# A change to a kernel

A Trainium2 kernel in raw Bass. Each change is traced through the code before it is run; then its result is given, and at the end why.

## The inputs

From the reference program:

~~~python
kernel_name = 'mk_perceiver_d1_seqx_r2_d4f21a'
~~~

The reference program's inputs, by name, type and shape:

~~~text
x: float32 [1, 512, 512]
ctx_768: float32 [1, 8192, 384]
L0_xattn_Wq: float32 [512, 512]
L0_xattn_bq: float32 [512]
L0_xattn_Wk: float32 [384, 512]
L0_xattn_bk: float32 [512]
L0_xattn_Wv: float32 [384, 512]
L0_xattn_bv: float32 [512]
L0_xattn_Wo: float32 [512, 512]
L0_xattn_bo: float32 [512]
L0_attn_Wq: float32 [512, 512]
L0_attn_Wk: float32 [512, 512]
L0_attn_Wv: float32 [512, 512]
L0_attn_Wo: float32 [512, 512]
L0_ffn_gate_w: float32 [512, 8]
L0_ffn_gate_b: float32 [8]
L0_ffn_w1: float32 [8, 512, 2048]
L0_ffn_b1: float32 [8, 2048]
L0_ffn_w2: float32 [8, 2048, 512]
L0_ffn_b2: float32 [8, 512]
~~~

## The kernel

This version passes the check below. Parts that the changes do not touch are left out, as marked.

~~~python
import numpy as np
import concourse.bass as bass
from concourse import mybir
from contextlib import ExitStack
F32 = mybir.dt.float32
F32R = mybir.dt.float32r
I32 = mybir.dt.int32
ALU = mybir.AluOpType
ACT = mybir.ActivationFunctionType
AX = mybir.AxisListType
P = 128
T, C, CK = 512, 512, 384
N = 8192
H, D = 16, 32
NT = T // P
NC = C // P
NK = CK // P
G, HG = NC, P // D
EPS = 1e-5
E, HID = 8, 2048
KB = 512
NB = N // KB
CB = KB // P
U = G * CB
RING = 8
WARM = 34
SP = 3
def bank(ps, i, n=512):
    return ps[:, i * 512:i * 512 + n]
def next_place(nc):
    return (nc.sbuf_base + 31) // 32 * 32
class Stage:
    pass
class LayerNorm:
    def __init__(self, s, ctx, name="ln"):
        nc = s.nc
        self.ps, self.eps, self.ident = s.ps, s.eps, s.ident
        self.stats, self.mv, self.std, self.rstd = \
            [ctx.enter_context(nc.sbuf_tensor(name + "_" + n, shape, F32))
             for n, shape in (("stats", [P, NT, 6]), ("mv", [P, NT, 2]), ("std", [P, NT]), ("rstd", [P, NT]))]
        (self.stats_done, self.mv_done, self.std_done, self.rstd_done, self.xn_done, self.turned, self.dve_kept,
         self.act_kept) = \
            [ctx.enter_context(nc.semaphore(name + "_" + n))
             for n in ("stats_done", "mv_done", "std_done", "rstd_done", "xn_done", "turned", "dve_kept", "act_kept")]
    def vector_moments(self, dve, before, src, tile=None):
        tiles = range(NT) if tile is None else (tile,)
        for t in tiles:
            dve.bn_stats(self.stats[:, t, :], src[:, t, :]).then_inc(self.stats_done, 1)
        for t in tiles:
            dve.wait_ge(self.stats_done, before * NT + t + 1)
            dve.bn_aggr(self.mv[:, t, :], self.stats[:, t, :]).then_inc(self.mv_done, 1)
# ... lines 52 to 60 stand in the diff
                              ALU.subtract, ALU.mult).then_inc(self.xn_done, 1)
    def tensor_turn(self, pe, before, src):
        for t in range(NT):
            pe.wait_ge(self.xn_done, before * NT + t + 1)
            for k in range(NC):
                last = pe.transpose(self.ps[:, k * 512 + t * P:k * 512 + t * P + P], src[:, t, k * P:k * P + P],
                                    self.ident[:, :])
                if t == NT - 1:
                    last.then_inc(self.turned, 1)
    def vector_keep(self, dve, before, dst):
        for k in range(0, NC, 2):
            dve.wait_ge(self.turned, before * NC + k + 1)
            dve.tensor_copy(dst[:, k, :], bank(self.ps, k)).then_inc(self.dve_kept, 1)
    def scalar_keep(self, act, before, dst):
        for k in range(1, NC, 2):
            act.wait_ge(self.turned, before * NC + k + 1)
            act.copy(dst[:, k, :], bank(self.ps, k)).then_inc(self.act_kept, 1)
    def wait_kept(self, eng, before):
        eng.wait_ge(self.dve_kept, (before + 1) * NC // 2)
        eng.wait_ge(self.act_kept, (before + 1) * NC // 2)
def cross_attention(s, d, wide, oacc, x1):
    nc, ps = s.nc, s.ps
    outer = ExitStack()
    with outer:
        def sb(ctx, name, shape, dt=F32):
            return ctx.enter_context(nc.sbuf_tensor(name, shape, dt))
        def sem(ctx, name):
            return ctx.enter_context(nc.semaphore(name))
        qs = wide[:, :, :].rearrange("p (j g) t -> p j g t", j=HG)
        qf = x1
        wk = [sb(outer, f"wk_{x}", [P, NK, C], F32R) for x in "hl"]
        wv = [sb(outer, f"wv_{x}", [P, NK, C], F32R) for x in "hl"]
        dacc_at = next_place(nc)
        dacc = sb(outer, "den_acc", [P, G, HG, T])
        ctxT = d["ctxT"].rearrange("(k p) n -> p k n", p=P)
        with ExitStack() as ctx:
            ks = sb(ctx, "k_stack", [P, 2, HG, KB], F32R)
            khl = sb(ctx, "k_split", [P, 2, KB], F32R)
            early = sb(ctx, "early", [P, 2])
            vb = sb(ctx, "v", [P, CB, G, P])
            ch = [sb(ctx, f"ctx_h{i}", [P, NK, KB], F32R) for i in range(2)]
            cl_at = next_place(nc)
            cl = [sb(ctx, f"ctx_l{i}", [P, NK, KB], F32R) for i in range(2)]
            pr_at = next_place(nc)
            pr = [sb(ctx, f"probs{i}", [P, HG, T]) for i in range(RING - 1)] + [x1]
            names = ("ctx_loaded", "ch_done", "cl_done", "v_made", "k_made", "v_kept", "kh_kept", "kl_kept",
                     "sa_ready", "sb_ready", "ea_done", "eb_done", "pv_done", "o_kept", "den_added")
            (ctx_loaded, ch_done, cl_done, v_made, k_made, v_kept, kh_kept, kl_kept,
             sa_ready, sb_ready, ea_done, eb_done, pv_done, o_kept, den_added) = \
                [sem(ctx, n) for n in names]
            k_stacked = [sem(ctx, f"k_stacked{g}") for g in range(G)]
            names = ("x_in", "ctx0_in", "wv_in", "wk_in", "wq_in_q_out", "small_in", "consts", "w_high", "w_low",
                     "q_done", "q_copied", "q_split", "q_stacked_pool", "q_stacked_first",
                     "q_stacked_second", "ident_in")
            (x_in, ctx0_in, wv_in, wk_in, wq_in_q_out, small_in, consts, w_high, w_low,
             q_done, q_copied, q_split, q_stacked_pool, q_stacked_first, q_stacked_second, ident_in) = \
# ... lines 117 to 120 left out
            x, xn = [at(n, [P, NT, C], s.wide_at + i * size) for i, n in enumerate(("x_in", "xn1"))]
# ... lines 122 to 131 left out
            with nc.Block() as block:
# ... lines 133 to 151 left out
                def stack_q(eng, g, n, done):
                    eng.wait_ge(q_split, g + n)
                    for j in range(HG):
                        for half in range(2):
                            src = (qh, ql)[half][g // 2][D * j:D * j + D, g % 2:g % 2 + n, :].bitcast(F32)
                            eng.dma_start(qs[64 * half:64 * half + 64, j, g:g + n, :].bitcast(F32)
                                          .rearrange("p g t -> p (g t)"),
                                          src.rearrange("p g t -> p (g t)").unsqueeze(1).broadcast_to([D, 2, n * T]))\
                               .then_inc(done, 16)
                @block.sync
                def _(sp):
                    def load(b, par):
                        sp.wait_ge(k_made, b * G - G)
                        src = ctxT[:, :, bass.ds(b * KB, KB)]
                        sp.dma_start(craw[par], src).then_inc(ctx_loaded, 16)
# ... lines 167 to 195 left out
                def _(pool):
                    pool.memset(s.eps[:, :], EPS).then_inc(consts, 1)
                    pool.memset(s.ones[:, :], 1.0).then_inc(consts, 1)
                    pool.wait_ge(s.ln.xn_done, NT)
# ... lines 200 to 219 left out
                def _(pe):
# ... lines 221 to 280 left out
                    s.ln.tensor_turn(pe, 0, xn)
                    pe.wait_ge(wq_in_q_out, 16)
                    s.ln.wait_kept(pe, 0)
# ... lines 284 to 337 left out
                def _(act):
# ... lines 339 to 346 left out
                    def keep_kh(b, g):
# ... lines 348 to 351 left out
                        act.activation(k_halves(m)[:, 0, :], bank(ps, 7), ACT.Identity,
                                       bias=s.bk[:, g:g + 1]).then_inc(kh_kept, 1)
# ... lines 354 to 365 left out
                    act.activation(early[:, 0:1], s.eps[:, :], ACT.Sqrt)
                    s.ln.scalar_roots(act, 0)
# ... lines 368 to 372 left out
                    s.ln.scalar_keep(act, 0, xnT)
                    act.wait_ge(wv_in, 16)
                    act.copy(wv[0][:, :, :], wv_raw).then_inc(w_high, 1)
                    act.activation(early[:, 1:2], s.eps[:, :], ACT.Exp)
# ... lines 377 to 418 left out
                def _(dve):
# ... lines 420 to 434 left out
                    s.ln.vector_moments(dve, 0, x)
                    s.ln.vector_normalise(dve, 0, x, xn)
# ... lines 437 to 439 left out
                    s.ln.vector_keep(dve, 0, xnT)
# ... lines 441 to 499 left out
def general_keys_values(s, d, kT_d, v_d, even):
    nc, ps = s.nc, s.ps
    with ExitStack() as ctx:
        def sb(name, shape, dt=F32):
            return ctx.enter_context(nc.sbuf_tensor(name, shape, dt))
# ... lines 505 to 512 left out
        with nc.Block() as block:
# ... lines 514 to 544 left out
            def _(act):
                with act.Fori(0, NB) as b:
                    act.wait_ge(stored, b * 32 + 32)
                    for g in range(G):
                        act.wait_ge(k_made, b * G + g + 1)
                        act.activation(kb[:, g, :], bank(ps, g), ACT.Identity, bias=s.bk[:, g:g + 1])\
# ... lines 551 to 558 left out
def general_heads(s, d, kT_d, v_d, even, oacc):
# ... lines 560 to 563 left out
    with ExitStack() as ctx:
        def sb(name, shape, dt=F32):
            return ctx.enter_context(nc.sbuf_tensor(name, shape, dt))
# ... lines 567 to 580 left out
        with nc.Block() as block:
# ... lines 582 to 632 left out
            def _(act):
                with act.Fori(0, H) as h:
                    with act.Fori(0, NT) as t:
                        r = h * NT + t
                        act.wait_ge(max_done, r + 1)
                        act.activation(sc[:, :], sc[:, :], ACT.Exp, bias=nmx[:, 0:1], accum_out=den[:, 0:1])\
                           .then_inc(e_done, 1)
            @block.vector
            def _(dve):
                dve.memset(flag[:, :], 1.0).then_inc(step, 1)
                with dve.Fori(0, H) as h:
                    with dve.Fori(0, NT) as t:
# ... lines 645 to 659 left out
                        then(6, dve.reciprocal(rden[:, :], den[:, :]))
# ... lines 661 to 683 left out
def sums(act, s, layer, g, junk, den, rden, junk_free):
    at = (layer * G + g) * 3
    for i, src in enumerate((den, rden)):
        if 2 * g + i:
            act.wait_ge(junk_free, 2 * g + i)
        act.activation(junk[:, :], src, ACT.Copy, accum_out=s.sums[:, at + i:at + i + 1]).then_inc(junk_free, 1)
# ... lines 690 to 693 left out
def test_and_output(s, d, oacc, dacc, x_out):
    nc, ps = s.nc, s.ps
    with ExitStack() as ctx:
        def sb(name, shape, dt=F32):
            return ctx.enter_context(nc.sbuf_tensor(name, shape, dt))
        def sem(name):
            return ctx.enter_context(nc.semaphore(name))
# ... lines 701 to 715 left out
        with nc.Block() as block:
# ... lines 717 to 757 left out
            def _(dve):
                for g in range(G):
                    dve.wait_ge(den_made, g + 1)
                    dve.reciprocal(rden[:, g, :], bank(ps, g)).then_inc(rec_done, 1)
                    dve.wait_ge(rec_done, g + 1)
                    divide(dve, s, 0, g, on[:, g, :], oacc[:, g, :], rden[:, g, :]).then_inc(div_done, 1)
                for t in range(NT):
# ... lines 765 to 768 left out
                    s.ln.vector_moments(dve, 1, x_out, t)
            @block.scalar
            def _(act):
                act.activation(junk[:, 0:1], s.eps[:, :], ACT.Sqrt).then_inc(root_ready, 1)
                act.wait_ge(root_ready, 1)
                for g in range(G):
                    act.wait_ge(div_done, g + 1)
                    act.activation(on[:, g, :], on[:, g, :], ACT.Identity, bias=s.bv[:, g:g + 1])\
# ... lines 777 to 781 left out
def cross_output(s, d, oacc, x_out):
    nc, ps = s.nc, s.ps
    with ExitStack() as ctx:
        def sb(name, shape, dt=F32):
            return ctx.enter_context(nc.sbuf_tensor(name, shape, dt))
# ... lines 787 to 792 left out
        with nc.Block() as block:
# ... lines 794 to 814 left out
            def _(act):
                for g in range(G):
                    act.activation(oacc[:, g, :], oacc[:, g, :], ACT.Identity, bias=s.bv[:, g:g + 1])\
# ... lines 818 to 823 left out
def self_attention(s, d, x, x_out, bad):
    nc, ps = s.nc, s.ps
    with ExitStack() as ctx:
        def sb(name, shape, dt=F32):
            return ctx.enter_context(nc.sbuf_tensor(name, shape, dt))
        def sem(name):
            return ctx.enter_context(nc.semaphore(name))
# ... lines 831 to 840 left out
        xn = sb("xn2", [P, NT, C])
# ... lines 842 to 866 left out
        def stack_q(eng, g):
            eng.wait_ge(ql_done, g + 2)
            for j in range(HG):
                for first, part, copies in ((32, qh, 2), (96, ql, 1)):
                    src = part[D * j:D * j + D, g:g + 2, :].bitcast(F32).rearrange("p g t -> p (g t)")
                    if copies > 1:
                        src = src.unsqueeze(1).broadcast_to([D, copies, 2 * T])
                    eng.dma_start(qs[first:first + D * copies, j, g:g + 2, :].bitcast(F32)
                                  .rearrange("p g t -> p (g t)"), src).then_inc(q_in[g // 2], 16)
# ... lines 876 to 884 left out
        with nc.Block() as block:
# ... lines 886 to 899 left out
            def _(pool):
# ... lines 901 to 904 left out
                pool.wait_ge(s.ln.xn_done, 2 * NT)
# ... lines 906 to 915 left out
            def _(pe):
                s.ln.tensor_turn(pe, 1, xn)
# ... lines 918 to 1000 left out
                        for m, (o, wo) in enumerate(((oTh, woh), (oTh, wol), (oTl, woh))):
                            last = pe.matmul(bank(ps, t), o[:, g, t * P:t * P + P], wo[:, g, :],
                                             start=(g == 0 and m == 0), stop=(g == G - 1 and m == 2))
                        if g == G - 1:
                            last.then_inc(y_made, 1)
                pe.wait_ge(min_done, 1)
                pe.matmul(ps[:, 4 * 512:4 * 512 + 1], s.ones[:, :], okm[:, :], start=True, stop=True)\
                  .then_inc(sum_made, 1)
            @block.vector
            def _(dve):
                s.ln.vector_normalise(dve, 1, x, xn)
                for k in range(NC):
                    dve.wait_ge(xh_kept, k + 1)
                    dve.tensor_tensor(xnT[1][:, k, :], bank(ps, k), xnT[0][:, k, :].bitcast(F32), ALU.subtract)\
                       .then_inc(xl_kept, 1)
                for g in range(G):
                    n = 2 * g + (NT if g >= 2 else 0)
                    dve.wait_ge(proj, n + 1)
                    dve.tensor_scalar(qf[:, g, :], bank(ps, 2 * g), float(D) ** -0.5, None, ALU.mult)\
                       .then_inc(q_step, 1)
                    dve.wait_ge(q_step, 2 * g + 1)
                    dve.tensor_copy(qh[:, g, :], qf[:, g, :]).then_inc(q_step, 1)
                    dve.wait_ge(q_step, 2 * g + 2)
                    dve.tensor_tensor(ql[:, g, :], qf[:, g, :], qh[:, g, :].bitcast(F32), ALU.subtract)\
                       .then_inc(ql_done, 1)
                    dve.wait_ge(k_step, g + 1)
                    dve.tensor_tensor(khl[:, 1, g, :], bank(ps, 2 * g + 1), khl[:, 0, g, :].bitcast(F32),
                                      ALU.subtract).then_inc(kl_done, 1)
                def finish(g):
                    dve.wait_ge(den_kept, g + 1)
                    if g >= 2:
                        dve.wait_ge(junk_free, g - 1)
                    dve.reciprocal(rden[g % 2][:, :], den[g % 2][:, :]).then_inc(r_done, 1)
                    dve.wait_ge(r_done, g + 1)
                    dve.wait_ge(o_made, g + 1)
                    divide(dve, s, 1, g, oT[:, g, :], bank(ps, 6), rden[g % 2][:, :]).then_inc(o_kept, 1)
                    dve.wait_ge(oh_kept, g + 1)
                    dve.tensor_tensor(oTl[:, g, :], oT[:, g, :], oTh[:, g, :].bitcast(F32), ALU.subtract)\
                       .then_inc(ol_kept, 1)
                dve.wait_ge(causal_in, 16)
                for g in range(G - 1):
                    finish(g)
                finish(G - 1)
                for t in range(NT):
                    dve.wait_ge(y_made, t + 1)
                    dve.tensor_tensor(x_out[:, t, :], x[:, t, :], bank(ps, t), ALU.add).then_inc(x_done, 1)
                    dve.wait_ge(x_done, t + 1)
                    s.ln.vector_moments(dve, 2, x_out, t)
                    if t == 0:
                        dve.wait_ge(junk_free, G)
                        dve.wait_ge(den_kept, G)
                        dve.wait_ge(o_kept, G)
                        dve.tensor_tensor(fine[:, :], s.sums[:, :], limit[:, 0, :], ALU.mult).then_inc(fine_done, 1)
                        dve.wait_ge(fine_done, 1)
                        dve.tensor_tensor(fine[:, :], fine[:, :], limit[:, 1, :], ALU.is_le).then_inc(fine_done, 1)
                        dve.wait_ge(fine_done, 2)
# ... lines 1057 to 1062 stand in the diff
                s.ln.scalar_roots(act, 1)
                act.copy(wh[0][:, :, :], w[0][:, :, :]).then_inc(wh_done, 1)
                act.copy(wh[1][:, :, :], w[1][:, :, :]).then_inc(wh_done, 1)
                for k in range(NC):
                    act.wait_ge(s.ln.turned, NC + k + 1)
                    act.copy(xnT[0][:, k, :], bank(ps, k)).then_inc(xh_kept, 1)
                act.copy(wh[2][:, :, :], w[2][:, :, :]).then_inc(wh_done, 1)
                act.activation(junk[:, 0:1], s.eps[:, :], ACT.Exp)
                for g in range(2):
                    act.wait_ge(proj, 2 * g + 2)
                    act.copy(khl[:, 0, g, :], bank(ps, 2 * g + 1)).then_inc(k_step, 1)
                for t in range(NT):
                    act.wait_ge(proj, 4 + t + 1)
                    act.copy(v[:, t, :], bank(ps, t)).then_inc(v_kept, 1)
                for g in range(2, G):
                    act.wait_ge(proj, NT + 2 * g + 2)
                    act.copy(khl[:, 0, g, :], bank(ps, 2 * g + 1)).then_inc(k_step, 1)
                def keep_den(g):
                    act.wait_ge(den_made, g + 1)
                    if g >= 2:
                        act.wait_ge(r_done, g - 1)
                    at = (G + g) * 3
                    act.activation(den[g % 2][:, :], bank(ps, 7), ACT.Copy,
                                   accum_out=s.sums[:, at:at + 1]).then_inc(den_kept, 1)
                def keep_oh(g):
                    act.wait_ge(o_kept, g + 1)
                    act.copy(oTh[:, g, :], oT[:, g, :]).then_inc(oh_kept, 1)
                def sum_reciprocal(g):
                    act.wait_ge(r_done, g + 1)
                    if g:
                        act.wait_ge(junk_free, g)
                    at = (G + g) * 3 + 1
                    act.activation(junk[:, :], rden[g % 2][:, :], ACT.Copy,
                                   accum_out=s.sums[:, at:at + 1]).then_inc(junk_free, 1)
                for h in range(H):
                    act.wait_ge(s_made, h + 1)
                    if h >= 2 * HG:
                        act.wait_ge(o_made, h // HG - 1)
                    act.activation(pr[h // HG % 2][:, h % HG, :], ps[:, 1536 * (h % 2):1536 * (h % 2) + TOT], ACT.Exp)\
                       .then_inc(e_done, 1)
                    if h == HG - 1:
                        act.copy(woh[:, :, :], w[3][:, :, :]).then_inc(wh_done, 1)
                    if h % HG == 2 and h > HG:
                        keep_den(h // HG - 1)
                    if h % HG == 1 and h > 2 * HG:
                        keep_oh(h // HG - 2)
                        sum_reciprocal(h // HG - 2)
                keep_den(G - 1)
                keep_oh(G - 2)
                sum_reciprocal(G - 2)
# ... lines 1113 to 1118 stand in the diff
        def sb(name, shape, dt=F32):
            return ctx.enter_context(nc.sbuf_tensor(name, shape, dt))
        def sem(name):
            return again(s, name)
        w = s.w
        ln = LayerNorm(s, ctx, "lng")
        w_again = sem("Gw_again")
        strip = sb("Gstrip", [P, T])
        qs = sb("Gq_stack_s", [P, HG, G, T], F32R)
        ks = sb("Gk_stack_s", [P, HG, G, T], F32R)
        v = sb("Gv_s", [P, NT, C])
        qh, ql = sb("Gqh_s", [P, G, T], F32R), sb("Gql_s", [P, G, T], F32R)
        khl = sb("Gkhl_s", [P, 2, G, T], F32R)
        early = ctx.enter_context(ExitStack())
        def eb(name, shape, dt=F32):
            return early.enter_context(nc.sbuf_tensor(name, shape, dt))
        xn_at = next_place(nc)
        xn = eb("Gxn2", [P, NT, C])
        qf = nc.alloc_sbuf_tensor_at("Gqf_s", [P, G, T], F32, offset=xn_at)
        xnT = [eb(f"GxnT2_{i}", [P, NC, T], F32R) for i in "hl"]
        wh = [eb(f"Gw{n}_high", [P, NC, C], F32R) for n in "qkv"]
        wl = [nc.alloc_sbuf_tensor_at(f"Gw{n}_low", [P, NC, C], F32R, offset=s.wide_at + 4 * i * NC * C)
              for i, n in enumerate("qkv")]
        wh_done, wl_done, xh_kept, xl_kept = [sem("G" + n) for n in ("wh_done_s", "wl_done_s", "xh_kept", "xl_kept")]
        strip_in = sem("Gstrip_in")
        first = [0, P, 512, 1024]
        width = [P * (t + 1) for t in range(NT)]
        kept = [sum(width[:t]) for t in range(NT)]
        tot = sum(width)
        tfirst = [0, 1024, 512, 512 + 256]
        twidth = [T - P * c for c in range(NT)]
        tkept = [sum(twidth[:c]) for c in range(NT)]
        proj = sem("Gs_proj")
        q_step, k_step, ql_done, kl_done = [sem("G" + n) for n in ("q_step", "k_step_s", "ql_done", "kl_done_s")]
        v_kept = sem("Gv_kept_s")
        q_in = [sem(f"Gq_in{g}") for g in range(G // 2)]
        k_in = [sem(f"Gk_in{g}") for g in range(G // 2)]
        bias_done, s_made, m_done, nm_done, e_done, r_done, n_done, np_done = \
            [sem("G" + n) for n in ("bias_done", "s_made", "m_done", "nm_done", "e_done", "r_done", "n_done", "np_done")]
        t_made, t_kept_a, t_kept_d, o_made, o_kept, y_made, x_done = \
            [sem("G" + n) for n in ("t_made", "t_kept_a", "t_kept_d", "o_made_s", "o_kept_s", "y_made_s", "x_done_s")]
        def stack_q(eng, g):
            eng.wait_ge(ql_done, g + 2)
            for j in range(HG):
                for half, part in enumerate((qh, ql)):
                    src = part[D * j:D * j + D, g:g + 2, :].bitcast(F32).rearrange("p g t -> p (g t)")
                    eng.dma_start(qs[64 * half:64 * half + 64, j, g:g + 2, :].bitcast(F32)
                                  .rearrange("p g t -> p (g t)"),
                                  src.unsqueeze(1).broadcast_to([D, 2, 2 * T])).then_inc(q_in[g // 2], 16)
        def stack_k(eng, g):
            eng.wait_ge(kl_done, g + 2)
            for j in range(HG):
                for half in range(2):
                    eng.dma_start(ks[64 * half:64 * half + 64, j, g:g + 2, :].bitcast(F32)
                                  .rearrange("p g t -> p (g t)"),
                                  khl[D * j:D * j + D, :, g:g + 2, :].bitcast(F32)
                                  .rearrange("p s g t -> p s (g t)")).then_inc(k_in[g // 2], 16)
        with nc.Block() as block:
            @block.tensor
            def _(pe):
                ln.tensor_turn(pe, 0, xn)
# ... lines 1180 to 1200 left out
            def _(dve):
                ln.vector_moments(dve, 0, x)
                ln.vector_normalise(dve, 0, x, xn)
# ... lines 1204 to 1220 left out
            def _(act):
                act.wait_ge(w_again, 64)
                act.copy(wh[0][:, :, :], w[0][:, :, :]).then_inc(wh_done, 1)
                ln.scalar_roots(act, 0)
                act.copy(wh[1][:, :, :], w[1][:, :, :]).then_inc(wh_done, 1)
                for k in range(NC):
                    act.wait_ge(ln.turned, k + 1)
# ... lines 1228 to 1250 left out
        SR = 4
        sc = [sb(f"Gscores{i}", [P, tot]) for i in range(SR)]
        pT = [nc.alloc_sbuf_tensor_at("GprobsT0", [P, HG, tot], F32, offset=s.wide_at), sb("GprobsT1", [P, HG, tot])]
        bias = [sb(f"Gbias{i}", [P, T]) for i in range(SR)]
# ... lines 1255 to 1259 left out
        with nc.Block() as block:
# ... lines 1261 to 1305 left out
                        scores(h + 2)
                    turn(h)
                    if h % HG == 0 and h:
                        weighted(h // HG - 1)
                weighted(G - 1)
                pe.wait_ge(o_kept, G)
                for t in range(NT):
                    for g in range(G):
                        last = pe.matmul(bank(ps, t), oT[:, g, t * P:t * P + P], w[3][:, g, :],
                                         start=(g == 0), stop=(g == G - 1))
                    last.then_inc(y_made, 1)
            @block.vector
            def _(dve):
                def finish(h):
                    dve.wait_ge(e_done, h * NT + NT)
                    dve.reciprocal(rden[:, h, :], den[:, h, :]).then_inc(r_done, 1)
                    dve.wait_ge(r_done, h + 1)
                    for t in (0, 1, 3):
                        p = sc[h % SR][:, kept[t]:kept[t] + width[t]]
                        dve.tensor_scalar(p, p, rden[:, h, t:t + 1], None, ALU.mult).then_inc(n_done, 1)
                def keep(h):
                    dve.wait_ge(t_made, h + 1)
                    if h >= 2 * HG and h % HG == 0:
                        dve.wait_ge(o_made, h // HG - 1)
                    g, j = h // HG, h % HG
                    dve.tensor_copy(pT[g % 2][:, j, 0:512], ps[:, 1536:2048]).then_inc(t_kept_d, 1)
                def keep_o(g):
                    dve.wait_ge(o_made, g + 1)
                    dve.tensor_copy(oT[:, g, :], bank(ps, 6 + g % 2)).then_inc(o_kept, 1)
                for h in range(H):
                    dve.wait_ge(bias_done, h + 1)
                    if h >= SR:
                        dve.wait_ge(t_made, h - SR + 1)
                    for t in range(NT):
                        dve.wait_ge(s_made, h * NT + max(t, 1) + 1)
                        dve.tensor_tensor_reduce(out=sc[h % SR][:, kept[t]:kept[t] + width[t]],
                                                 in0=ps[:, first[t]:first[t] + width[t]],
                                                 in1=bias[h % SR][:, T - width[t]:T], scale=1.0, scalar=NEG,
                                                 op0=ALU.add, op1=ALU.max, accum_out=mx[:, h, t:t + 1])\
                           .then_inc(m_done, 1)
                    dve.wait_ge(m_done, h * NT + NT)
                    dve.tensor_scalar(nmx[:, h, :], mx[:, h, :], -1.0, None, ALU.mult).then_inc(nm_done, 1)
                    if h:
                        finish(h - 1)
                    if h >= 2:
                        keep(h - 2)
                    if h % HG == 2 and h > HG:
                        keep_o(h // HG - 1)
                finish(H - 1)
                keep(H - 2)
                keep(H - 1)
                keep_o(G - 1)
                for t in range(NT):
                    dve.wait_ge(y_made, t + 1)
                    dve.tensor_tensor(x_out[:, t, :], x[:, t, :], bank(ps, t), ALU.add).then_inc(x_done, 1)
                    dve.wait_ge(x_done, t + 1)
# ... lines 1362 to 1367 stand in the diff
                    g, j = h // HG, h % HG
                    act.wait_ge(t_made, h + 1)
                    if h >= 2 * HG and h % HG == 0:
                        act.wait_ge(o_made, h // HG - 1)
                    act.copy(pT[g % 2][:, j, 512:512 + 384], ps[:, 1536 + 1024:1536 + 1024 + 384])\
                       .then_inc(t_kept_a, 1)
                    act.copy(pT[g % 2][:, j, 896:1280], ps[:, 1536 + 512:1536 + 512 + 384]).then_inc(t_kept_a, 1)
                for h in range(H):
                    act.wait_ge(nm_done, h + 1)
                    for t in range(NT):
                        p = sc[h % SR][:, kept[t]:kept[t] + width[t]]
                        act.activation(p, p, ACT.Exp, bias=nmx[:, h, t:t + 1],
                                       accum_out=den[:, h, t:t + 1]).then_inc(e_done, 1)
# ... lines 1381 to 1386 stand in the diff
                    pool.wait_ge(r_done, h + 1)
                    p = sc[h % SR][:, kept[2]:kept[2] + width[2]]
                    pool.tensor_scalar(p, p, rden[:, h, 2:3], None, ALU.mult).then_inc(np_done, 1)
                pool.wait_ge(strip_in, 16)
                for h in range(H):
                    if h >= SR:
                        pool.wait_ge(m_done, (h - SR + 1) * NT)
                    pool.tensor_scalar(bias[h % SR][:, :], strip[:, :], 2.0 ** (-8.0 / H * (h + 1)), None, ALU.mult)\
                        .then_inc(bias_done, 1)
                    if h >= 2:
                        scale(h - 2)
                scale(H - 2)
                scale(H - 1)
NEG = -3.0e38
def feed_forward(s, d, x, out):
    nc, ps = s.nc, s.ps
    HC = HID // 512
    TILES = T // P + E
    with ExitStack() as ctx:
        def sb(name, shape, dt=F32):
            return ctx.enter_context(nc.sbuf_tensor(name, shape, dt))
        def sem(name):
            return ctx.enter_context(nc.semaphore(name))
        table = sb("table", [1, TILES + 1], I32)
        read_at, write_at = sb("read_at", [P, TILES], I32), sb("write_at", [P, TILES], I32)
        weight = sb("slot_weight", [P, TILES])
        w1 = [nc.alloc_sbuf_tensor_at(f"w1_{i}", [P, NC, 512], F32, offset=s.wide_at + 4 * i * NC * 512)
              for i in range(HC)]
        w2 = [sb(f"w2_{i}", [P, 4, C]) for i in range(HC)]
        brow, pick = sb("bias_rows", [P, HID + C], F32R), sb("pick_rows", [P, P], F32R)
        table_done, slots_done, rows_out = [sem(n) for n in ("table_done", "slots_done", "rows_out")]
        xn_d, x_d = [nc.dram_tensor(n, (T, C), F32).ap() for n in ("xn_d", "x2_d")]
        b1_d, b2_d, bias_out = s.b1_d, s.b2_d, s.bias_out
        WC = 2 * HC
        w_in = [sem(f"w_in{i}") for i in range(WC)]
        raw = w1 + w2
        wh = [sb(f"wsplit_h{i}", [P, 4, 512], F32R) for i in range(HC)]
        wl = [sb(f"wsplit_l{i}", [P, 4, 512], F32R) for i in range(HC)]
        wh_done, wl_done, w2_used, h_made = [sem(n) for n in ("wh_done", "wl_done", "w2_used", "h_made")]
        def high(act, n, i, wait_free=True):
            act.wait_ge(w_in[i], n * 16 + 16)
            if wait_free:
                if i < HC:
                    act.wait_ge(w2_used, n * HC + i + 1)
                else:
                    act.wait_ge(h_made, n * HC + i - HC + 1)
            act.copy(wh[i % HC][:, :, :], raw[i][:, :, :]).then_inc(wh_done, 1)
        def low(dve, n, i):
            dve.wait_ge(wh_done, n * WC + i + 1)
            dve.tensor_tensor(wl[i % HC][:, :, :], raw[i][:, :, :], wh[i % HC][:, :, :].bitcast(F32),
                              ALU.subtract).then_inc(wl_done, 1)
        xg = [sb(f"xg_{i}", [P, NC, P], F32R) for i in "hl"]
        xg_made, xgh_kept, xgl_kept = [sem(n) for n in ("xg_made", "xgh_kept", "xgl_kept")]
        def keep(dve, it):
            turned = bank(ps, 6).rearrange("p (k n) -> p k n", n=P)
            dve.wait_ge(xg_made, it + 1)
# ... lines 1443 to 1455 left out
        with ExitStack() as rc:
            def rb(name, shape, dt=F32):
                return rc.enter_context(nc.sbuf_tensor(name, shape, dt))
            xn = rb("xn3", [P, NT, C])
# ... lines 1460 to 1466 left out
            gw, gb, tri, iota8, iotaT = s.gw, s.gb, s.tri, s.iota8, s.iotaT
            A = [rb(f"route{i}", [P, NT, E]) for i in range(12)]
            (lg, ex, sco, e1, c1, o1, s2, c2, oh, pre, rk, tmp) = A
            S = [rb(f"tok{i}", [P, NT]) for i in range(11)]
            (m, sm, rs, m1, i1, m2, i2, v1, v2, es, wt) = S
            sums = rb("sums", [P, E])
            cum = [rb(f"cum{i}", [P, 2 * E]) for i in range(4)]
            nt4 = rb("nt4", [P, E, 4])
            cmp = rb("cmp", [P, TILES, E])
            tabf = rb("tabf", [P, TILES + 1])
            step, lg_made, shifted, exped, rank_made, oh_ready, put_done, slots_made, cleared, chosen_done = \
                [rc.enter_context(nc.semaphore(n)) for n in ("r_step", "lg_made", "shifted", "exped", "rank_made",
                                                             "oh_ready", "put_done", "slots_made", "r_cleared",
                                                             "chosen_done")]
            def row(t):
                return t[:, :].unsqueeze(2).broadcast_to([P, NT, E])
            i8 = iota8[:, :].unsqueeze(1).broadcast_to([P, NT, E])
            with nc.Block() as block:
                @block.sync
                def _(sp):
                    for i in range(HC):
                        sp.dma_start(raw[i][:, :, :], d["w12"][E - 1, i, :, :, :]).then_inc(w_in[i], 16)
                    sp.dma_start(x_d.rearrange("(t p) c -> p t c", p=P), x[:, :, :]).then_inc(rows_out, 16)
                    sp.wait_ge(s.ln.xn_done, 3 * NT)
                    sp.dma_start(xn_d.rearrange("(t p) c -> p t c", p=P), xn[:, :, :]).then_inc(rows_out, 16)
                    for i in range(HC, WC):
                        sp.dma_start(raw[i][:, :, :], d["w12"][E - 1, i, :, :, :]).then_inc(w_in[i], 16)
                    sp.wait_ge(rows_out, 32)
                @block.tensor
                def _(pe):
                    s.ln.tensor_turn(pe, 2, xn)
                    pe.wait_ge(s.routing_in, 128)
                    s.ln.wait_kept(pe, 1)
                    for t in range(NT):
                        for k in range(NC):
                            last = pe.matmul(ps[:, t * E:t * E + E], xnT[:, k, t * P:t * P + P], gw[:, k, :],
                                             start=(k == 0), stop=(k == NC - 1))
                    last.then_inc(lg_made, 1)
                    stay_awake(pe, 5)
                    pe.wait_ge(oh_ready, 1)
                    pe.matmul(ps[:, 512:512 + NT * E], s.ones[:, :], pre[:, :, :], start=True, stop=False)
                    pe.matmul(ps[:, 512:512 + NT * E], tri[:, :], oh[:, :, :], start=False, stop=True)
                    pe.matmul(ps[:, 1024:1024 + E], s.ones[:, :], sums[:, :], start=True,
                              stop=True).then_inc(rank_made, 1)
                    stay_awake(pe, 5)
                    pe.wait_ge(chosen_done, NT)
                    for k in range(NC):
                        for t in range(NT):
                            last = pe.matmul(ps[:, 6 * 512 + k * P:6 * 512 + k * P + P], xn[:, t, k * P:k * P + P],
                                             chosen[:, t, :], start=(t == 0), stop=(t == NT - 1))
                    last.then_inc(xg_made, 1)
                    for t in range(NT):
                        pe.wait_ge(put_done, t + 1)
                        last = pe.matmul(ps[:, 1536:1536 + 2 * TILES], put[:, t, :],
                                         what[:, t, :, :].rearrange("p a b -> p (a b)"),
                                         start=(t == 0), stop=(t == NT - 1))
# ... lines 1523 to 1529 stand in the diff
                    act.wait_ge(shifted, 1)
                    act.activation(ex[:, :, :], tmp[:, :, :], ACT.Exp).then_inc(exped, 1)
                    for i in range(2, HC):
                        high(act, 0, i, False)
                @block.gpsimd
                def _(pool):
                    pool.memset(brow[:, :].bitcast(F32), 0.0)
                    pool.memset(pick[:, :].bitcast(F32), 0.0).then_inc(cleared, 1)
                    pool.wait_ge(cleared, 1)
                    pool.memset(pick[0:2, :].bitcast(F32), 1.0)
                    pool.wait_ge(bias_out, 64)
                    load_biases(pool, b1_d[:, E - 1, :], b2_d[:, E - 1, :])
                @block.vector
                def _(dve):
                    n = [0]
                    def then(ins):
                        n[0] += 1
                        ins.then_inc(step, 1)
# ... lines 1548 to 1554 stand in the diff
                    dve.wait_ge(lg_made, 1)
                    psl = ps[:, 0:NT * E].rearrange("p (t e) -> p t e", e=E)
                    then(dve.tensor_tensor(lg[:, :, :], psl, gb[:, :].unsqueeze(1).broadcast_to([P, NT, E]), ALU.add))
                    then(dve.tensor_reduce(m[:, :], lg[:, :, :], AX.X, ALU.max))
                    dve.tensor_tensor(tmp[:, :, :], lg[:, :, :], row(m), ALU.subtract).then_inc(shifted, 1)
                    dve.wait_ge(exped, 1)
                    then(dve.tensor_reduce(sm[:, :], ex[:, :, :], AX.X, ALU.add))
                    then(dve.reciprocal(rs[:, :], sm[:, :]))
                    then(dve.tensor_tensor(sco[:, :, :], ex[:, :, :], row(rs), ALU.mult))
                    def top(src, val, idx, eq, cand):
                        then(dve.tensor_reduce(val[:, :], src[:, :, :], AX.X, ALU.max))
                        then(dve.tensor_tensor(eq[:, :, :], src[:, :, :], row(val), ALU.is_equal))
                        then(dve.scalar_tensor_tensor(cand[:, :, :], eq[:, :, :], -float(E), i8, ALU.mult, ALU.add))
                        then(dve.tensor_reduce(idx[:, :], cand[:, :, :], AX.X, ALU.min))
                        then(dve.tensor_scalar(idx[:, :], idx[:, :], float(E), None, ALU.add))
                    top(sco, m1, i1, e1, c1)
                    then(dve.tensor_tensor(o1[:, :, :], i8, row(i1), ALU.is_equal))
                    then(dve.scalar_tensor_tensor(s2[:, :, :], o1[:, :, :], -2.0, sco[:, :, :], ALU.mult, ALU.add))
                    top(s2, m2, i2, e1, c2)
                    for val, idx, v in ((m1, i1, v1), (m2, i2, v2)):
                        then(dve.tensor_scalar(v[:, :], val[:, :], 0.0, None, ALU.is_gt))
                        then(dve.scalar_tensor_tensor(v[:, :], idx[:, :], 1.0, v[:, :], ALU.add, ALU.mult))
                    then(dve.tensor_tensor(es[:, :], v1[:, :], v2[:, :], ALU.max))
                    then(dve.tensor_scalar(es[:, :], es[:, :], -1.0, None, ALU.add))
                    then(dve.tensor_tensor(oh[:, :, :], i8, row(es), ALU.is_equal))
                    then(dve.memset(pre[:, 0, :], 0.0))
                    for t in range(1, NT):
                        then(dve.tensor_tensor(pre[:, t, :], pre[:, t - 1, :], oh[:, t - 1, :], ALU.add))
                    dve.tensor_tensor(sums[:, :], pre[:, NT - 1, :], oh[:, NT - 1, :], ALU.add).then_inc(oh_ready, 1)
                    then(dve.tensor_tensor(tmp[:, :, :], sco[:, :, :], oh[:, :, :], ALU.mult))
                    then(dve.tensor_reduce(wt[:, :], tmp[:, :, :], AX.X, ALU.add))
                    dve.wait_ge(rank_made, 1)
                    for j in range(4):
                        then(dve.tensor_scalar(nt4[:, :, j], ps[:, 1024:1024 + E], float(P * j), None, ALU.is_gt))
                    then(dve.memset(nt4[:, E - 1, 0:1], 1.0))
                    then(dve.tensor_reduce(cum[0][:, 0:E], nt4[:, :, :], AX.X, ALU.add))
                    for i in range(3):
                        then(dve.tensor_tensor(cum[i + 1][:, 0:E], cum[i][:, 0:E],
                                               cum[i][:, 2 ** i:E + 2 ** i], ALU.add))
                    incl = cum[3][:, 0:E].unsqueeze(1).broadcast_to([P, TILES, E])
                    then(dve.tensor_tensor(cmp[:, :, :], incl, iotaT[:, :].unsqueeze(2).broadcast_to([P, TILES, E]),
                                           ALU.is_gt))
                    then(dve.tensor_reduce(tabf[:, 0:TILES], cmp[:, :, :], AX.X, ALU.add))
                    then(dve.tensor_scalar(tabf[:, 0:TILES], tabf[:, 0:TILES], -1.0, 0.0, ALU.add, ALU.max))
                    then(dve.tensor_scalar(tabf[:, TILES:TILES + 1], cum[3][:, 0:1], 2.0, None, ALU.max))
                    dve.tensor_copy(table[:, :], tabf[0:1, :]).then_inc(table_done, 1)
                    base = cum[3][:, 1:E + 1].unsqueeze(1).broadcast_to([P, NT, E])
                    then(dve.tensor_scalar(rk[:, :, :], ps[:, 512:512 + NT * E].rearrange("p (t e) -> p t e", e=E),
                                           1.0, None, ALU.add))
                    then(dve.scalar_tensor_tensor(tmp[:, :, :], base, float(P), rk[:, :, :], ALU.mult, ALU.add))
                    then(dve.tensor_tensor(tmp[:, :, :], tmp[:, :, :], oh[:, :, :], ALU.mult))
                    then(dve.tensor_reduce(pos[:, :], tmp[:, :, :], AX.X, ALU.add))
                    then(dve.tensor_scalar(pos[:, :], pos[:, :], -1.0, None, ALU.add))
                    mk = marks[:, :].unsqueeze(1).broadcast_to([P, NT, TILES + 1])
                    then(dve.tensor_tensor(past[:, :, :], mk, pos[:, :].unsqueeze(2).broadcast_to([P, NT, TILES + 1]),
                                           ALU.is_le))
# ... lines 1611 to 1632 left out
        with ExitStack() as ec:
# ... lines 1634 to 1650 left out
            with nc.Block() as block:
# ... lines 1652 to 1670 left out
                def _(pool):
# ... lines 1672 to 1677 left out
                    def step(i):
                        pool.tensor_tensor(spare[:, i:i + 1], s.eps[:, :], s.eps[:, :], ALU.add)
# ... lines 1680 to 1809 left out
def layer(nc, d, out):
    s = Stage()
    s.nc = nc
    with ExitStack() as ctx:
        def sb(name, shape, dt=F32):
            return ctx.enter_context(nc.sbuf_tensor(name, shape, dt))
# ... lines 1816 to 1819 left out
        s.eps = sb("eps", [P, 1])
        s.ones = sb("ones", [P, P])
        s.ln = LayerNorm(s, ctx)
# ... lines 1823 to 1898 left out
~~~

## The check

Each version is built for the chip and then run in the instruction-level simulator with its race detector on. The run must end, and the outputs must be finite and agree with the reference within bounds. A version can fail by a data race, a semaphore race, a deadlock, NaN or inf, wrong values, a read of memory that it has not written, or a refusal by the build. The simulator fills memory that was never written with NaN and refuses most reads of bytes that still belong to an earlier tile. The race detector takes semaphore waits and drains, with what follows from them, as order. Queue order serves between TensorE's matmuls and transposes, except in the row-tile case below; on another engine it does not order a compute instruction's write after an earlier compute instruction's read, whatever the distance. It also counts as data races, when nothing orders them, two engines on one PSUM bank and 32-partition quadrant, reads included; two matmuls from different row tiles of one tiling mode into one bank and quadrant; and two Pool instructions in which different Q7 cores both read or both write the same 16 partitions, the cores being counted from each operand's start partition. A wait on an engine's compute instruction covers its earlier compute instructions. Most reads of SBUF or PSUM bytes last written under another tensor's name are refused, padding included.

## Change 1, to the kernel above

~~~diff
--- before.py
+++ after.py
@@ -52,9 +52,13 @@
     def scalar_roots(self, act, before):
         act.wait_ge(self.mv_done, before * NT + NT)
         act.activation(self.std[:, :], self.mv[:, :, 1], ACT.Sqrt, bias=self.eps[:, 0:1]).then_inc(self.std_done, 1)
-    def vector_normalise(self, dve, before, src, dst):
+    def vector_inverse(self, dve, before):
         dve.wait_ge(self.std_done, before + 1)
         dve.reciprocal(self.rstd[:, :], self.std[:, :]).then_inc(self.rstd_done, 1)
+    def vector_normalise(self, dve, before, src, dst):
+        self.vector_inverse(dve, before)
+        self.vector_scale(dve, before, src, dst)
+    def vector_scale(self, dve, before, src, dst):
         dve.wait_ge(self.rstd_done, before + 1)
         for t in range(NT):
             dve.tensor_scalar(dst[:, t, :], src[:, t, :], self.mv[:, t, 0:1], self.rstd[:, t:t + 1],
@@ -1057,6 +1061,7 @@
                         dve.tensor_reduce(okm[:, :], fine[:, :], AX.X, ALU.min).then_inc(min_done, 1)
                 dve.wait_ge(sum_made, 1)
                 dve.tensor_scalar(bad[:, :], ps[:, 4 * 512:4 * 512 + 1], float(P), None, ALU.is_lt)
+                s.ln.vector_inverse(dve, 2)
             @block.scalar
             def _(act):
                 act.wait_ge(s.w_loaded, 64)
@@ -1113,6 +1118,7 @@
                 act.activation(s.ln.std[:, 0:1], s.eps[:, :], ACT.Sqrt)
                 keep_oh(G - 1)
                 sum_reciprocal(G - 1)
+                s.ln.scalar_roots(act, 2)
 def general_self(s, d, x, x_out):
     nc, ps = s.nc, s.ps
     with ExitStack() as ctx:
@@ -1362,6 +1368,8 @@
                     ln.vector_moments(dve, 1, x_out, t)
                 dve.wait_ge(ln.mv_done, 2 * NT)
                 dve.tensor_copy(s.ln.mv[:, :, :], ln.mv[:, :, :])
+                dve.wait_ge(ln.std_done, 2)
+                dve.reciprocal(s.ln.rstd[:, :], s.ln.std[:, :])
             @block.scalar
             def _(act):
                 def keep(h):
@@ -1381,6 +1389,8 @@
                     if h:
                         keep(h - 1)
                 keep(H - 1)
+                act.wait_ge(ln.mv_done, 2 * NT)
+                act.activation(s.ln.std[:, :], ln.mv[:, :, 1], ACT.Sqrt, bias=s.eps[:, 0:1]).then_inc(ln.std_done, 1)
             @block.gpsimd
             def _(pool):
                 def scale(h):
@@ -1523,7 +1533,6 @@
                     last.then_inc(slots_made, 1)
                 @block.scalar
                 def _(act):
-                    s.ln.scalar_roots(act, 2)
                     s.ln.scalar_keep(act, 2, xnT)
                     for i in range(2):
                         high(act, 0, i, False)
@@ -1548,7 +1557,7 @@
                         dve.wait_ge(step, n[0])
                     for c in cum:
                         dve.memset(c[:, :], 0.0)
-                    s.ln.vector_normalise(dve, 2, x, xn)
+                    s.ln.vector_scale(dve, 2, x, xn)
                     s.ln.vector_keep(dve, 2, xnT)
                     for i in range(2):
                         low(dve, 0, i)
~~~

### Trace

1. The diff, hunk by hunk.
- LayerNorm: `vector_normalise` splits into `vector_inverse` (wait `std_done`, reciprocal into `rstd`, inc `rstd_done`) and `vector_scale` (wait `rstd_done`, four `tensor_scalar`).
- `self_attention`, vector: `s.ln.vector_inverse(dve, 2)` is added after the write of `bad`.
- `self_attention`, scalar: `s.ln.scalar_roots(act, 2)` is added at the end.
- `general_self`, vector: a wait `ln.std_done >= 2` and a reciprocal from `s.ln.std` to `s.ln.rstd`.
- `general_self`, scalar: a wait `ln.mv_done >= 8` and a Sqrt from `ln.mv[:, :, 1]` into `s.ln.std`, incrementing `ln.std_done`.
- `feed_forward`, scalar: `scalar_roots(act, 2)` is removed.
- `feed_forward`, vector: `vector_normalise(2)` becomes `vector_scale(2)`.
No PSUM bank and no new buffer is touched.

2. The split itself. For `before` 0 and 1, `vector_normalise` emits the same sequence: wait `std_done >= before + 1`, reciprocal, wait `rstd_done >= before + 1`, four scales. The instruction stream there is identical, and the self-engine wait between reciprocal and scale remains, which VectorE needs, because its pipeline flush does not make a read-after-write safe.

3. Counts on `s.ln`. NT = 4. `mv_done` receives 4 per normalisation: 4 after `vector_moments(dve, 0, x)`, 8 after the test-and-output moments, 12 after `vector_moments(dve, 2, x_out, t)` for t = 0..3. `scalar_roots(act, 2)` waits 2*4 + 4 = 12. `std_done`: 1 from cross attention, 2 from `scalar_roots(act, 1)`, 3 from the new call. `vector_inverse(dve, 2)` waits 3, then brings `rstd_done` to 3. `vector_scale(dve, 2)` waits 3. All values match, and each increment is produced once.

4. Can the new tail of `self_attention` deadlock? The scalar tail is Sqrt preload, `keep_oh(3)`, `sum_reciprocal(3)`, then the wait for 12. The vector side at t = 0 waits `junk_free >= G`, i.e. 4, the fourth being `sum_reciprocal(3)`, which stands before the new wait. `den_kept >= 4` and `oh_kept >= 4` also come from before it. At t = 3 the vector engine issues the last `bn_aggr`, making 12. It then waits `sum_made`, whose printed producer waits `min_done`, raised in the vector t = 0 branch. Only afterwards does it wait `std_done >= 3`. The waits run one way, with no cycle. PE's omitted lines already had to finish for `y_made`, and none of PE's printed waits names `std_done` or `rstd_done`.

5. Does the new Sqrt write of `std` clash with the preload? The earlier line is `act.activation(s.ln.std[:, 0:1], s.eps[:, :], ACT.Sqrt)`, with no increment of its own; both write column 0. It precedes `keep_oh(3)`, whose copy brings `oh_kept` to 4. Vector `finish(G - 1)` executes `dve.wait_ge(oh_kept, g + 1)`, which is 4, before the t loop. The moments at t = 3 come after that wait and raise `mv_done` to 12, which the new activation awaits. A wait on the copy covers the earlier preload, so the write pair is ordered through the vector engine.

6. Does it overwrite `std` while the reciprocal of layer 1 still reads it? That reciprocal raised `rstd_done` to 2 before the vector engine's later instructions. The wait on `mv_done >= 12` covers earlier vector instructions. Ordered as well.

7. Is `rstd` overwritten while the layer-1 scales read it on the same engine? Queue order alone would not serve for a write after a read. The chain is: scales on vector, later `bn_aggr` raising `mv_done` to 12, scalar wait, Sqrt raising `std_done` to 3, vector wait, reciprocal. The `std_done` wait closes the loop back to the vector engine.

8. Reads of fresh data. The Sqrt reads all four `mv` variances after 12; the biggest wait covers t = 0..2 too. `std` is [P, NT] and fully written by it, so the reciprocal does not inherit the preload value. Operands are fp32 SBUF, bias is a [P, 1] pointer as before. A Copy follows the Sqrt preload; cheap functions sit in every table set according to the Trainium skill on ScalarE, and table loads are placed by the compiler.

9. `general_self`, deadlock question. Its `ln` has its own semaphores: `scalar_roots(act, 0)` gives `std_done` = 1, and the new Sqrt gives 2, so `dve.wait_ge(ln.std_done, 2)` cannot be met by the first one. `mv_done` reaches 4 + 4 = 8 after the t loop. The scalar wait stands after `keep(H - 1)`, so the `t_kept_a` increments PE may need are already issued. On the vector side the wait comes after all moments. No cycle.

10. `general_self`, values and memory. The `s.ln.mv` copy takes the new moments; the Sqrt takes the same variances from `ln.mv`, and the reciprocal refreshes `s.ln.rstd`. So a replaced `x_out` is scaled with matching statistics. Both engines only read `ln.mv` at the end. Earlier accesses to `s.ln.std` and `s.ln.rstd` lie in preceding Blocks. The new reciprocal carries no increment; its reader is in a later Block. The neighbouring `tensor_copy` to `s.ln.mv` has the same cross-Block dependence, so Block end has to order it. The call site and `again` are left out; they are not guessed at.

11. What left `feed_forward`? The scalar wait on `mv_done` and the vector wait on `std_done`. The scalar queue now starts with `scalar_keep(act, 2, xnT)`, waiting `turned >= 2*4 + k + 1`, that is 10 and 12 for k = 1, 3. Those increments come from transposes after `xn_done`, hence after the scale. `xnT` is written only after that wait. The vector scale reads `mv` and `rstd`, both living in the layer's context, after `rstd_done >= 3`. No printed line in this block reads or writes `std`, and ACT's Exp still waits `shifted`.

12. Weighing. Counts match at 12, 3 and 3, and no wait is circular. The riskiest new access is the full write of `s.ln.std` at the end of `self_attention`, after an unsignalled preload to the same column. It is closed by `dve.wait_ge(oh_kept, g + 1)` in `finish(G - 1)` followed by the `mv_done` wait. The remaining doubt is the omitted glue around the conditional path. The forecast is that the version passes.

Verdict before the run: it passes the check (chance of passing: 90 in 100).

### Result

The version passed the check.

## Why change 1 passed

A near version deadlocked:

~~~text
DeadlockException: Deadlock detected!
simulate(): machine quiescent with 39 timeline(s) still parked — deadlock:
  core 0 I-4441: parked on SemWait { wait: SyncWait { sync_type: semaphore, id: 161, ant_name: Some("ol_kept"), wait_mode: sem_ge_imm, wait_value: Some(4), wait_reg: None }, receive_overhead_ns: 29 }
  core 0 I-4534: parked on SemWait { wait: SyncWait { sync_type: semaphore, id: 160, ant_name: Some("oh_kept"), wait_mode: sem_ge_imm, wait_value: Some(4), wait_reg: None }, receive_overhead_ns: 7 }
~~~

From that version to this one:

~~~diff
--- before.py
+++ after.py
@@ -1117,7 +1117,7 @@
                 sum_reciprocal(G - 2)
                 act.activation(s.ln.std[:, 0:1], s.eps[:, :], ACT.Sqrt)
-                s.ln.scalar_roots(act, 2)
                 keep_oh(G - 1)
                 sum_reciprocal(G - 1)
+                s.ln.scalar_roots(act, 2)
 def general_self(s, d, x, x_out):
     nc, ps = s.nc, s.ps
~~~

`scalar_roots(act, 2)` begins with `act.wait_ge(self.mv_done, before * NT + NT)`, that is 2*4 + 4 = 12. The vector engine reaches 12 only in `for t in range(NT)`, after `finish(G - 1)`, which waits `dve.wait_ge(oh_kept, g + 1)`, that is 4. The fourth `oh_kept` comes from `keep_oh(G - 1)` on the scalar engine, whose stream runs in order. At t = 0 the vector engine also waits `dve.wait_ge(junk_free, G)`, and the fourth of those comes from `sum_reciprocal(G - 1)`. Both calls must therefore precede the wait for 12. In this version they do.

The near version placed `scalar_roots(act, 2)` before them. The scalar engine waited for moments, and the vector engine waited for the copy behind that wait. The message shows waits parked on `oh_kept` at 4 and `ol_kept` at 4. The first is likely the vector wait in `finish(G - 1)`. The second is likely downstream, because `ol_kept` rises only after `oh_kept`; its waiter is in lines left out. The message names neither engine.

The deciding rule comes from the code: a wait may not stand ahead of an instruction on its own queue on which its increments depend. The message agrees.

On a chip. No chip run of this version is shown, and a pass in the simulator leaves that open.

The trace in hindsight. The forecast was right. Step 4 decided it: it placed `sum_reciprocal(3)` "before the new wait", named `oh_kept >= 4` as well, and found no cycle; the near run shows that this order matters. Recounted: `mv_done` 4, 8, 12; `std_done` and `rstd_done` 3; `turned` 10 and 12 for k = 1 and 3; the `general_self` counts 8 and 2. They agree with the code. 

Step 10 rested on the left-out call site and `again`, and on Block end ordering the unsignalled reciprocal. Step 4 leaned on omitted PE lines. The pass settles these for the checker on the path it took; whether `general_self` ran is not shown, so its new lines count as not run.

To carry over. When a wait is moved into an engine's tail, list what its increments depend on, and check that every one of those that this same engine issues stands before the wait: here `keep_oh(G - 1)` and `sum_reciprocal(G - 1)` before `mv_done` at 12.
